# A change to a kernel

A Trainium2 kernel in raw Bass. Each change is traced through the code before it is run; then its result is given, and at the end why.

## The inputs

The reference program's inputs, by name, type and shape:

~~~text
x: float32 [16, 512, 384]
adj: float32 [16, 512, 512]
L0_gnn_Wq: float32 [384, 384]
L0_gnn_bq: float32 [384]
L0_gnn_Wk: float32 [384, 384]
L0_gnn_bk: float32 [384]
L0_gnn_Wv: float32 [384, 384]
L0_gnn_bv: float32 [384]
L0_gnn_beta: float32 []
L1_gnn_Wl: float32 [2, 384, 384]
L1_gnn_bl: float32 [2, 384]
L1_gnn_Ws: float32 [2, 384, 384]
L1_gnn_bs: float32 [2, 384]
L1_gnn_Wr: float32 [2, 384, 384]
L1_gnn_br: float32 [2, 384]
L1_gnn_ln_w: float32 [2, 384]
L1_gnn_ln_b: float32 [2, 384]
~~~

## The kernel

This version passes the check below. Parts that the changes do not touch are left out, as marked.

~~~python
from contextlib import ExitStack
from math import sqrt
import concourse.bass as bass
from concourse import mybir
F32 = mybir.dt.float32
F16 = mybir.dt.float16
ALU = mybir.AluOpType
ACT = mybir.ActivationFunctionType
P = 128
B, N, D = 16, 512, 384
H = 12
HD = D // H
T = N // P
C = D // P
G = P // HD
UNITS = H * T
STEPS = UNITS // G
LAYERS = 2
PT_RING = 6
SP_RING = 3
W_SCALE = 16.0
SCORE_SCALE = 1.0 / (sqrt(HD) * W_SCALE * W_SCALE)
MASKED = -9000000000000000.0 / SCORE_SCALE
TEMPER = 1.0 / sqrt(D)
LN_EPS, CTX_EPS = 1e-5, 1e-12
BIG = 3.0e38
PACK = 16 * 3 * G
WQ, WK, WV = 0, 1, 2
BV, GAIN1, BETA1 = 0, 7, 8
SPLITS = ((0, 0), (0, 1), (1, 0))
def w_mix(layer, mat):
    return 3 + 3 * layer + mat
def b_mix(layer, mat):
    return 1 + 3 * layer + mat
U_SLOTS = (8.5, 9.5, 10.4, 10.6)
U_EXP_SLOTS = (11, 11, 12, 12)
PER = {"v": T, "qk": 2 * C, "h1": C, "xt": C, "gt": C, "u": LAYERS * T, "pr": LAYERS * 3 * T, "wt": LAYERS * T,
       "cx": LAYERS * T, "ot": C}
def side_work(attending, mixing, ahead, lagging=True):
    out = []
    if attending:
        out += [(0, "v", 0, 0), (1, "v", 0, 1), (3, "v", 0, 2), (5, "v", 0, 3), (6, "qk", 0, 4)]
        out += [(24.5, "ot", 0, 0), (36, "ot", 0, 1)]
    if lagging:
        out += [(3.5, "ot", -1, 2)]
    if mixing:
        for layer in range(LAYERS):
            s = 20 * layer
            out += [(7, "xt", -1, d) if layer == 0 else (25, "gt", -1, d) for d in range(C)]
            out += [(s + U_SLOTS[t], "u", -1, T * layer + t) for t in range(T)]
            out += [(s + 11 + p * 3 // 4, "pr", -1, 3 * T * layer + p) for p in range(3 * T)]
            out += [(s + 15 + t, "wt", -1, T * layer + t) for t in range(T)]
            out += [(s + 20 + t, "cx", -1, T * layer + t) for t in range(T)]
    if attending:
        out += [(8, "qk", 0, 5)]
    if ahead:
        out += [(18 + 3 * d / 4, "h1", 1, d) for d in range(C)]
        out += [(22.5, "qk", 1, 0), (24, "qk", 1, 1), (27, "qk", 1, 2), (45, "qk", 1, 3)]
    return sorted(out, key=lambda w: w[0])
def banks(work):
    table, last = {}, {}
    for r, (slot, kind, db, k) in enumerate(work):
        bank = (len(work) - 1 - r) % 3
        table[kind, db, k] = (bank, last.get(bank))
        last[bank] = (kind, db, k)
    return table, last
def build(nc, x, adj, weights, rows, cols, beta, out):
    ctx = ExitStack()
    with ctx:
        def sb(name, shape, dt=F32):
            return ctx.enter_context(nc.sbuf_tensor(name, shape, dt))
        def sem(name):
            return ctx.enter_context(nc.semaphore(name))
        w16 = sb("w16", [P, 9, C, 2, D], F16)
        q_pack = sb("q_pack", [3 * HD, H, N], F16)
        k_pack = sb("k_pack", [3 * HD, H, N], F16)
        qk_split = sb("qk_split", [P, 2, 2, N], F16)
        v_nat = sb("v_nat", [P, T, D])
        h1t = sb("h1t", [P, 2, C, N], F16)
        ht = sb("ht", [P, 2, C, N], F16)
        x_res = sb("x_res", [P, T, D])
        x2 = sb("x2", [P, T, D])
        xn = sb("xn", [P, T, D])
        maskb = sb("maskb", [P, T, N])
        mask_t = sb("mask_t", [P, N])
        adj_mix = sb("adj_mix", [P, T, N])
        sp = sb("sp", [P, SP_RING, N])
        pt = sb("pt", [P, PT_RING, N])
        u_sb = sb("u_sb", [P, T, N])
        wt = sb("wt", [P, 2, T, N], F16)
        wd = sb("wd", [P, 2, 2, T, P], F16)
        h16 = sb("h16", [P, 2, 2, T, D], F16)
        hf = sb("hf", [P, 2, D])
        hs = sb("hs", [P, T, D])
        hr = sb("hr", [P, 2, N])
        o_t = sb("o_t", [P, N])
        o_n = sb("o_n", [P, T, P])
        row_t = sb("row_t", [P, 9, D])
        col_t = sb("col_t", [P, 4, C])
        col16 = sb("col16", [P, 2, C])
        beta_t = sb("beta_t", [P, 2])
        ident = sb("ident", [P, P])
        tri = sb("tri", [P, 2, 2, P], F16)
        neg_max = sb("neg_max", [P, UNITS])
        z_att = sb("z_att", [P, UNITS])
        rz_att = sb("rz_att", [P, UNITS])
        u_stat = sb("u_stat", [P, 7, T])
        ln_st = sb("ln_st", [P, 4, T, 2, 6])
        ln_mv = sb("ln_mv", [P, 4, T, 2])
        ln_ve = sb("ln_ve", [P, 4, T])
        ln_rs = sb("ln_rs", [P, 4, T])
        minus_half = sb("minus_half", [P, T])
        ps_s = ctx.enter_context(nc.psum_tensor("ps_s", [P, 2, N], F32))
        ps_pt = ctx.enter_context(nc.psum_tensor("ps_pt", [P, 2, N], F32))
        ps_o = ctx.enter_context(nc.psum_tensor("ps_o", [P, N], F32))
        ps_side = ctx.enter_context(nc.psum_tensor("ps_side", [P, 3, N], F32))
# ... lines 117 to 146 left out
        xt_hi = sem("xt_hi")
        gt_hi = sem("gt_hi")
        gt_lo = sem("gt_lo")
        u_shift = sem("u_shift")
        u_exp = sem("u_exp")
        u_weighted = sem("u_weighted")
        u_den = sem("u_den")
        u_inv = sem("u_inv")
        u_norm = sem("u_norm")
        u_diag = sem("u_diag")
        pr_hi = sem("pr_hi")
        pr_lo = sem("pr_lo")
        wt_hi = sem("wt_hi")
        wd_ready = sem("wd_ready")
        ln_stat = [sem(f"ln_stat{k}") for k in range(4)]
        ln_aggr = [sem(f"ln_aggr{k}") for k in range(4)]
        ln_eps = [sem(f"ln_eps{k}") for k in range(4)]
        ln_inv = [sem(f"ln_inv{k}") for k in range(4)]
        ln_out = [sem(f"ln_out{k}") for k in range(4)]
        fin_gain = sem("fin_gain")
        fin_pre = sem("fin_pre")
        fin = sem("fin")
        LN1, LN2, CTX0, CTX1 = range(4)
        MOST, REST = range(T - 1), range(T - 1, T)
        GROUPS = {LN1: [range(T)], LN2: [range(T)], CTX0: [MOST, REST], CTX1: [MOST, REST]}
        NCONST = 4
        def later(i):
            return not isinstance(i, int) or i > 0
        def count(eng, value):
            return value if isinstance(value, int) else eng.to_reg(value)
        def packing(w, m, b):
            if w == 1 and m < 2:
                return (packed[w][m], PACK * b) if later(b) else (first_keys[m], PACK)
            return packed[w][m], PACK * (b + 1)
        def nodes(t):
            return slice(P * t, P * t + P)
        def by_tile(dram, i):
            if isinstance(i, int):
                return dram[i].rearrange("(t p) d -> p t d", p=P)
            return dram[bass.ds(i, 1)].rearrange("o (t p) d -> p (o t) d", p=P)
        PRE, FIRST, SECOND, BODY, LAST, TAIL = "pre", "first", "second", "body", "last", "tail"
        WORK = {PRE: [(0, "h1", 1, d) for d in range(C)] + [(0, "qk", 1, k) for k in range(4)],
                FIRST: side_work(True, False, True, False), SECOND: side_work(True, True, True),
                BODY: side_work(True, True, True), LAST: side_work(True, True, False),
                TAIL: side_work(False, True, False)}
        BEFORE = {FIRST: PRE, SECOND: FIRST, BODY: SECOND, LAST: BODY, TAIL: LAST}
        TABLE = {k: banks(w)[0] for k, w in WORK.items()}
        ENDS = {k: banks(w)[1] for k, w in WORK.items()}
        MIXING, AHEAD = (SECOND, BODY, LAST, TAIL), (FIRST, SECOND, BODY)
        def unit(i, n):
            if n >= 0:
                return (i, n) if isinstance(i, int) and i < B or not isinstance(i, int) else None
            return (i - 1, n + UNITS) if later(i) else None
        def bank_of(phase, kind, db, k):
            return TABLE[phase][kind, db, k][0]
        def pieces(phase, slot, kinds):
            return [w for w in WORK[phase] if int(w[0]) == slot and w[1] in kinds]
        STATS_SLOTS = (39, 40, 41, 43)
        MIX_WEIGHT_SLOTS = (3, 7, 11, 15, 19, 23)
        def stage_of(j):
            return j if j < 2 else 2 + j % 2
        def turn_of(j):
            return 1 if j < 2 else j // 2
        def staged(j):
            if j < 2:
                flat = pt[:, :, :].rearrange("p r n -> p (r n)")[:, j * C * D:(j + 1) * C * D]
            else:
                flat = (u_sb, adj_mix)[j % 2][:, :, :].rearrange("p t n -> p (t n)")[:, 0:C * D]
            return flat.rearrange("p (c d) -> p c d", c=C)
        block = ctx.enter_context(nc.Block())
        @block.tensor
        def _(pe):
            def take_bank(phase, i, kind, db, k):
                bank, before = TABLE[phase][kind, db, k]
                shift = 0
                if before is None and phase in BEFORE:
                    before, shift = ENDS[BEFORE[phase]].get(bank), -1
                if before is not None:
                    bk, bdb, bidx = before
                    pe.wait_ge(emptied[bk], PER[bk] * (i + bdb + shift) + bidx + 1)
                return ps_side[:, bank, :]
            def split_product(dst, left, right, chunks):
                last = None
                terms = [(c, a, b) for c in chunks for a, b in SPLITS]
                for n, (c, a, b) in enumerate(terms):
                    last = nc.tensor.matmul(dst, left(c, a), right(c, b), start=(n == 0),
                                            stop=(n == len(terms) - 1))
                return last
            def turn(dst, src, tiles):
                for j in tiles:
                    last = nc.tensor.transpose(dst[:, nodes(j)], src(j), ident[:, :])
                return last
            def piece(phase, i, kind, db, k):
                b = i + db
                dst = take_bank(phase, i, kind, db, k)
                layer = k // (PER[kind] // LAYERS) if kind in ("u", "pr", "wt", "cx") else 0
                if kind == "v":
                    pe.wait_ge(emptied["h1"], PER["h1"] * b + C)
                    if isinstance(b, int) and b == 0:
                        pe.wait_ge(w_lo, 3)
                    last = split_product(dst[:, 0:D], lambda c, a: h1t[:, a, c, nodes(k)],
                                         lambda c, a: w16[:, WV, c, a, :], range(C))
                elif kind == "qk":
                    pe.wait_ge(emptied["h1"], PER["h1"] * b + C)
                    last = split_product(dst, lambda c, a: w16[:, WQ + k % 2, c, a, nodes(k // 2)],
                                         lambda c, a: h1t[:, a, c, :], range(C))
                elif kind in ("h1", "xt", "gt"):
                    ln = {"h1": LN1, "xt": LN2, "gt": CTX0}[kind]
                    pe.wait_ge(ln_out[ln], T * b + T)
                    last = turn(dst, lambda j: xn[:, j, nodes(k)], range(T))
                elif kind == "u":
                    if layer == 0:
                        pe.wait_ge(emptied["xt"], PER["xt"] * b + C)
                    else:
                        pe.wait_ge(gt_hi, C * b + C)
# ... lines 262 to 276 left out
                    pe.wait_ge(u_norm, PER["u"] * b + k + 1)
                    last = turn(dst, lambda j: u_sb[:, k % T, nodes(j)], range(T))
                elif kind == "cx":
                    t = k % T
                    if t == 0:
                        pe.wait_ge(emptied["wt"], PER["wt"] * b + T * (layer + 1))
                        pe.wait_ge(wd_ready, 2 * (PER["wt"] * b + T * (layer + 1)))
                        pe.wait_ge(pr_hi, 2 * LAYERS * T * b + 2 * T * (layer + 1))
                        pe.wait_ge(pr_lo, 2 * LAYERS * T * b + 2 * T * (layer + 1))
                    terms = [(side, c) for c in range(T) for side in range(2)
                             if c == t or (c > t and side == 0) or (c < t and side == 1)]
                    n = 0
                    for side, c in terms:
                        for a, bb in SPLITS:
                            lhs = wd[:, side, a, t, :] if c == t else wt[:, a, c, nodes(t)]
                            last = nc.tensor.matmul(dst[:, 0:D], lhs, h16[:, side, bb, c, :], start=(n == 0),
                                                    stop=(n == 3 * len(terms) - 1))
                            n += 1
                else:
                    pe.wait_ge(o_t_ready, C * b + k + 1)
                    last = turn(dst, lambda j: o_t[:, nodes(j)], range(T))
                last.then_inc(filled[kind], 1)
            def side(phase, i, slot):
                for _, kind, db, k in pieces(phase, slot, PER):
                    piece(phase, i, kind, db, k)
            def scores(i, n):
                m, t, g = n // 16, n // 4 % 4, n % 4
                if n % 16 == 0:
                    for w in range(2):
                        done, due = packing(w, m, i)
                        pe.wait_ge(done, due)
                if n >= 2 or later(i):
                    pe.wait_ge(masked, UNITS * i + n - 1)
                h = G * m + g
                nc.tensor.matmul(ps_s[:, n % 2, :], q_pack[:, h, nodes(t)], k_pack[:, h, :], start=True,
                                 stop=True).then_inc(scored, 1)
            def turn_probs(i, n):
                pe.wait_ge(exped, UNITS * i + n + 1)
                if n >= 2 or later(i):
                    pe.wait_ge(pt_ready, UNITS * i + n - 1)
                turn(ps_pt[:, n % 2, :], lambda j: sp[:, n % SP_RING, nodes(j)], range(T)).then_inc(p_turned, 1)
            def values(i, k):
                m, t = k // T, k % T
                pe.wait_ge(pt_ready, UNITS * i + G * k + G)
                if k == 0:
                    pe.wait_ge(emptied["v"], PER["v"] * i + T)
                if t == 0 and (m > 0 or later(i)):
                    pe.wait_ge(o_t_ready, C * i + m)
                for c in range(T):
                    for g in range(G):
                        last = nc.tensor.matmul(ps_o[HD * g:HD * g + HD, nodes(t)],
                                                v_nat[:, c, P * m + HD * g:P * m + HD * g + HD],
                                                pt[:, (G * k + g) % PT_RING, nodes(c)], start=(c == 0),
                                                stop=(c == T - 1), tile_position=(0, HD * g))
                last.then_inc(pv_done, 1)
            def iteration(phase, i):
                for n in range(UNITS):
                    if n == 2 and unit(i, n - 6):
                        values(i - 1, STEPS - 1)
                    if unit(i, n) and n + 1 < UNITS:
                        scores(i, n + 1)
                    elif phase in AHEAD:
                        scores(i + 1, 0)
                    side(phase, i, n)
                    if n % G == 2 and n > 2 and unit(i, n - 6):
                        values(i, (n - 6) // G)
                    if unit(i, n - 1):
                        turn_probs(*unit(i, n - 1))
            pe.wait_ge(consts, NCONST)
            pe.wait_ge(w_lo, 2)
            side(PRE, -1, 0)
            scores(0, 0)
            iteration(FIRST, 0)
            iteration(SECOND, 1)
            with pe.Fori(2, B - 1) as i:
                iteration(BODY, i)
            iteration(LAST, B - 1)
            iteration(TAIL, B)
        @block.scalar
        def _(act):
            def exps(i, n):
                act.wait_ge(masked, UNITS * i + n + 1)
                nc.scalar.activation(sp[:, n % SP_RING, :], sp[:, n % SP_RING, :], ACT.Exp,
                                     bias=neg_max[:, n:n + 1], scale=-1.0,
                                     accum_out=z_att[:, n:n + 1]).then_inc(exped, 1)
            def take_probs(i, n):
                act.wait_ge(p_turned, UNITS * i + n + 1)
                if n >= PT_RING or later(i):
                    act.wait_ge(pv_done, STEPS * i + (n - PT_RING) // G + 1)
                nc.scalar.activation(pt[:, n % PT_RING, :], ps_pt[:, n % 2, :], ACT.Copy).then_inc(pt_ready, 1)
            def take_output(i, m):
                act.wait_ge(pv_done, STEPS * i + T * (m + 1))
                if m > 0 or later(i):
                    act.wait_ge(filled["ot"], C * i + m)
                nc.scalar.activation(o_t[:, :], ps_o[:, :], ACT.Copy).then_inc(o_t_ready, 1)
            def side(phase, i, slot):
                for _, kind, db, k in pieces(phase, slot, ("h1", "qk", "xt", "gt", "pr", "wt")):
                    b = i + db
                    src = ps_side[:, bank_of(phase, kind, db, k), :]
                    if kind == "pr" and k % (3 * T) >= 2 * T:
                        continue
                    if kind != "pr":
                        act.wait_ge(filled[kind], PER[kind] * b + k + 1)
                    if kind == "h1":
                        nc.scalar.activation(h1t[:, 0, k, :], src, ACT.Relu).then_inc(h1_hi, 1)
                    elif kind == "xt":
                        nc.scalar.activation(ht[:, 0, k, :], src, ACT.Relu).then_inc(xt_hi, 1)
                    elif kind == "qk":
                        w, m = k % 2, k // 2
                        if m > 0:
                            done, due = packing(w, m - 1, b)
                            act.wait_ge(done, due)
                        elif later(b):
                            act.wait_ge(packed[w][C - 1], PACK * b)
                        nc.scalar.activation(qk_split[:, w, 0, :], src, ACT.Identity,
                                             bias=col16[:, w, m:m + 1]).then_inc(qk_hi, 1)
                    elif kind == "gt":
                        if k > 1 or later(b):
                            act.wait_ge(gt_lo, C * b + max(k - 1, 0))
                            act.wait_ge(gt_hi, C * b + max(k - 1, 0))
                        nc.scalar.activation(hr[:, k % 2, :], src, ACT.Relu, bias=col_t[:, 3, k:k + 1],
                                             scale=col_t[:, 2, k:k + 1]).then_inc(emptied["gt"], 1)
                    elif kind == "pr":
                        mat, t = (k % (3 * T)) // T, k % T
                        act.wait_ge(emptied["pr"], PER["pr"] * b + k + 1)
                        nc.scalar.activation(h16[:, mat, 0, t, :], hf[:, k % 2, :], ACT.Copy).then_inc(pr_hi, 1)
                    else:
                        t = k % T
                        nc.scalar.activation(wt[:, 0, :, nodes(t)], src.rearrange("p (c q) -> p c q", c=T),
                                             ACT.Copy).then_inc(wt_hi, 1)
            def exp_mix(b, layer, t):
                k0 = PER["u"] * b + T * layer
                act.wait_ge(filled["u"], k0 + T)
                act.wait_ge(u_shift, k0 + t + 1)
                nc.scalar.activation(u_sb[:, t, :], u_sb[:, t, :], ACT.Exp, bias=u_stat[:, 6, t:t + 1],
                                     scale=TEMPER, accum_out=u_stat[:, 1, t:t + 1]).then_inc(u_exp, 1)
            def weight_hi(j):
                act.wait_ge(w_loaded[stage_of(j)], 16 * turn_of(j))
                nc.scalar.activation(w16[:, j, :, 0, :], staged(j), ACT.Copy, scale=W_SCALE).then_inc(w_hi, 1)
            def iteration(phase, i):
                for n in range(UNITS):
                    if unit(i, n):
                        exps(i, n)
                    if unit(i, n - 2):
                        take_probs(*unit(i, n - 2))
                    if n == 2 and unit(i, n - 6):
                        take_output(i - 1, C - 1)
                    if n in (19, 35) and unit(i, n):
                        take_output(i, n // 16 - 1)
                    if phase == FIRST and n in MIX_WEIGHT_SLOTS:
                        weight_hi(3 + MIX_WEIGHT_SLOTS.index(n))
                    for layer in range(LAYERS):
                        for t in range(T):
                            if phase in MIXING and n - 20 * layer == U_EXP_SLOTS[t]:
                                exp_mix(i - 1, layer, t)
                    side(phase, i, n)
            act.wait_ge(consts, NCONST)
            for j in range(3):
                weight_hi(j)
            act.wait_ge(w_lo, 2)
            side(PRE, -1, 0)
            iteration(FIRST, 0)
            iteration(SECOND, 1)
            with act.Fori(2, B - 1) as i:
                iteration(BODY, i)
            iteration(LAST, B - 1)
            iteration(TAIL, B)
        @block.vector
        def _(dve):
            def mask_scores(i, n):
                t = n // 4 % 4
                if n < G * T and n % G == 0:
                    dve.wait_ge(mask_ready, T * i + t + 1)
                if n >= SP_RING or later(i):
                    dve.wait_ge(p_turned, UNITS * i + n - SP_RING + 1)
                due = count(dve, UNITS * i + n + 1)
                dve.wait_ge(consts, NCONST)
                dve.wait_ge(scored, due)
                nc.vector.tensor_tensor_reduce(sp[:, n % SP_RING, :], ps_s[:, n % 2, :], maskb[:, t, :],
                                               -SCORE_SCALE, BIG, ALU.add, ALU.min,
                                               neg_max[:, n:n + 1]).then_inc(masked, 1)
            def make_mask(b, t):
                dve.wait_ge(mask_loaded[t], 16 * (b + 1))
                if t > 0 or later(b):
                    dve.wait_ge(mask_ready, T * b + t)
                nc.vector.tensor_scalar(mask_t[:, :], maskb[:, t, :], 0.0, MASKED, ALU.is_le,
                                        ALU.mult).then_inc(mask_half, 1)
                dve.wait_ge(mask_half, T * b + t + 1)
                nc.vector.scalar_tensor_tensor(out=maskb[:, t, :], in0=maskb[:, t, :], scalar=beta_t[:, 1:2],
                                               in1=mask_t[:, :], op0=ALU.mult, op1=ALU.add).then_inc(mask_ready, 1)
            def normalise_output(i, m):
                n0 = 16 * m
                dve.wait_ge(exped, UNITS * i + n0 + 16)
                nc.vector.reciprocal(rz_att[:, n0:n0 + 16], z_att[:, n0:n0 + 16]).then_inc(rz_ready, 1)
            def stats(ln, src, t, part=0):
                nc.vector.bn_stats(ln_st[:, ln, t, part, :], src).then_inc(ln_stat[ln], 1)
            def aggregate(ln, b, tiles=range(T)):
                parts = 2 if ln == LN2 else 1
                due = count(dve, parts * (T * b + tiles[-1] + 1))
                dve.wait_ge(consts, NCONST)
                dve.wait_ge(ln_stat[ln], due)
                for t in tiles:
                    nc.vector.bn_aggr(ln_mv[:, ln, t, :],
                                      ln_st[:, ln, t, 0:parts, :].rearrange("p a s -> p (a s)")).then_inc(ln_aggr[ln], 1)
            def normalise(ln, b, src, tiles=range(T)):
                dve.wait_ge(ln_inv[ln], len(GROUPS[ln]) * b + 1 + (tiles[0] == T - 1))
                for t in tiles:
                    nc.vector.tensor_scalar(xn[:, t, :], src[:, t, :], ln_mv[:, ln, t, 0:1], ln_rs[:, ln, t:t + 1],
                                            ALU.subtract, ALU.mult).then_inc(ln_out[ln], 1)
            def side(phase, i, slot):
                for _, kind, db, k in pieces(phase, slot, PER):
# ... lines 488 to 490 left out
                    if kind == "v":
                        if isinstance(b, int) and b == 0 and k == 0:
                            dve.wait_ge(rows_loaded, 16)
                        if later(b) and k == 0:
                            dve.wait_ge(pv_done, STEPS * b)
                        dve.wait_ge(filled["v"], PER["v"] * b + k + 1)
                        nc.vector.scalar_tensor_tensor(out=v_nat[:, k, :], in0=src[:, 0:D], scalar=1.0 / W_SCALE,
                                                       in1=row_t[:, BV, :], op0=ALU.mult,
                                                       op1=ALU.add).then_inc(emptied["v"], 1)
                    elif kind == "qk":
                        w, m = k % 2, k // 2
                        dve.wait_ge(qk_hi, PER["qk"] * b + k + 1)
                        nc.vector.scalar_tensor_tensor(out=qk_split[:, w, 1, :], in0=src, scalar=col16[:, w, m:m + 1],
                                                       in1=qk_split[:, w, 0, :], op0=ALU.add,
                                                       op1=ALU.subtract).then_inc(emptied["qk"], 1)
                    elif kind in ("h1", "xt"):
                        dst, hi = (h1t, h1_hi) if kind == "h1" else (ht, xt_hi)
# ... lines 508 to 534 left out
                                                       in1=row_t[:, b_mix(layer, mat), :], op0=ALU.mult,
                                                       op1=ALU.add).then_inc(emptied["pr"], 1)
                    elif kind == "wt":
                        t = k % T
                        dve.wait_ge(wt_hi, PER["wt"] * b + k + 1)
                        nc.vector.tensor_tensor(wt[:, 1, :, nodes(t)], src.rearrange("p (c q) -> p c q", c=T),
                                                wt[:, 0, :, nodes(t)], ALU.subtract).then_inc(emptied["wt"], 1)
                    elif kind == "cx":
                        t = k % T
                        if t == 0:
                            dve.wait_ge(u_diag, PER["u"] * b + T * (layer + 1))
                            dve.wait_ge(emptied["pr"], PER["pr"] * b + 3 * T * (layer + 1))
                        dve.wait_ge(filled["cx"], PER["cx"] * b + k + 1)
                        nc.vector.scalar_tensor_tensor(out=xn[:, t, :], in0=hs[:, t, :], scalar=u_stat[:, 5, t:t + 1],
                                                       in1=src[:, 0:D], op0=ALU.mult,
                                                       op1=ALU.add).then_inc(emptied["cx"], 1)
                        dve.wait_ge(emptied["cx"], PER["cx"] * b + k + 1)
                        stats(CTX0 + layer, xn[:, t, :], t)
                    else:
                        dve.wait_ge(rz_ready, C * b + k + 1)
                        if k > 0 or later(b):
                            dve.wait_ge(x_res_ready, C * b + k)
                        dve.wait_ge(filled["ot"], PER["ot"] * b + k + 1)
                        nc.vector.tensor_tensor(o_n[:, :, :].rearrange("p t (g e) -> p (t g) e", g=G),
                                                src.rearrange("p (a e) -> p a e", e=HD),
                                                rz_att[:, 16 * k:16 * k + 16].unsqueeze(2).to_broadcast([P, 16, HD]),
                                                ALU.mult).then_inc(emptied["ot"], 1)
            def between(phase, i, slot):
                mixing, ahead, b = phase in MIXING, phase in AHEAD, i - 1
                if mixing:
                    if slot == 5:
                        dve.wait_ge(x_res_ready, C * b + C)
                        for t in range(T):
                            stats(LN2, x_res[:, t, D - P:D], t, 1)
                    if slot == 5.5:
                        aggregate(LN2, b)
                    if slot == 6:
                        if later(b):
                            dve.wait_ge(fin, T * b)
                        normalise(LN2, b, x_res)
                    for layer in range(LAYERS):
                        s = slot - 20 * layer
                        k0 = PER["u"] * b + T * layer
                        for t in [t for t in range(T) if s == U_EXP_SLOTS[t] + 0.5]:
                            if layer == 0 and t == 0:
                                dve.wait_ge(adj_loaded, 16 * (b + 1))
                            dve.wait_ge(u_exp, k0 + t + 1)
                            nc.vector.tensor_tensor_reduce(u_sb[:, t, :], u_sb[:, t, :], adj_mix[:, t, :], 1.0, 0.0,
                                                           ALU.mult, ALU.add,
                                                           u_stat[:, 2, t:t + 1]).then_inc(u_weighted, 1)
                        if s == 13:
                            dve.wait_ge(u_weighted, k0 + T)
                            nc.vector.scalar_tensor_tensor(out=u_stat[:, 3, :], in0=u_stat[:, 1, :], scalar=1e-10,
                                                           in1=u_stat[:, 2, :], op0=ALU.mult,
                                                           op1=ALU.add).then_inc(u_den, 1)
                            dve.wait_ge(u_den, LAYERS * b + layer + 1)
                            nc.vector.reciprocal(u_stat[:, 4, :], u_stat[:, 3, :]).then_inc(u_inv, 1)
                        if s in (16, 17):
                            for t in (2 * (s - 16), 2 * (s - 16) + 1):
                                dve.wait_ge(u_norm, k0 + t + 1)
                                nc.vector.tensor_tensor_reduce(mask_t[:, nodes(t)], u_sb[:, t, nodes(t)], ident[:, :], 1.0, 0.0,
                                                               ALU.mult, ALU.add,
                                                               u_stat[:, 5, t:t + 1]).then_inc(u_diag, 1)
                    for ln, s in ((CTX0, slot - 20), (CTX1, slot - 40)):
                        if s == 2.5:
                            aggregate(ln, b, MOST)
                        if s == 3.5:
                            aggregate(ln, b, REST)
                            normalise(ln, b, xn, MOST)
                        if s == 4:
                            normalise(ln, b, xn, REST)
                    if slot in (45, 46, 47, 47.5):
                        t = (45, 46, 47, 47.5).index(slot)
                        if t == 0:
                            dve.wait_ge(x2_saved, 16 * (b + 1))
                        dve.wait_ge(fin_pre, T * b + t + 1)
                        nc.vector.scalar_tensor_tensor(out=x2[:, t, :], in0=xn[:, t, :], scalar=0.0,
                                                       in1=x2[:, t, :], op0=ALU.max,
                                                       op1=ALU.add).then_inc(fin, 1)
                if phase != TAIL and slot in STATS_SLOTS:
                    if slot == STATS_SLOTS[0]:
                        dve.wait_ge(x_res_ready, C * i + C - 1)
                    t = STATS_SLOTS.index(slot)
                    stats(LN2, x_res[:, t, 0:D - P], t)
                if phase != TAIL and slot == 8:
                    make_mask(i, T - 1)
                if slot % 16 == 2 and unit(i, slot - 6):
                    before, first = unit(i, slot - 6)
                    normalise_output(before, first // 16)
                if ahead:
                    if slot in range(11, 11 + T):
                        if slot == 11:
                            dve.wait_ge(x1_loaded, 16 * (i + 2))
                        stats(LN1, xn[:, slot - 11, :], slot - 11)
                    if slot == 14.5:
                        aggregate(LN1, i + 1)
                    if slot == 16.5:
                        normalise(LN1, i + 1, xn, range(T // 2))
                    if slot == 17.5:
                        normalise(LN1, i + 1, xn, range(T // 2, T))
                    if slot == 38 and mixing:
                        dve.wait_ge(u_diag, PER["u"] * b + PER["u"])
                    if slot in (38, 42, 46):
                        make_mask(i + 1, (slot - 38) // 4)
            def weight_lo(j):
                dve.wait_ge(w_hi, j + 1)
                nc.vector.scalar_tensor_tensor(out=w16[:, j, :, 1, :], in0=staged(j), scalar=W_SCALE,
                                               in1=w16[:, j, :, 0, :], op0=ALU.mult,
                                               op1=ALU.subtract).then_inc(w_lo, 1)
            def iteration(phase, i):
                for n in range(UNITS):
                    if unit(i, n) and n + 1 < UNITS:
                        mask_scores(i, n + 1)
                    elif phase in AHEAD:
                        mask_scores(i + 1, 0)
                    if phase == FIRST and n in MIX_WEIGHT_SLOTS:
                        weight_lo(3 + MIX_WEIGHT_SLOTS.index(n))
                    between(phase, i, n)
                    side(phase, i, n)
                    between(phase, i, n + 0.5)
            dve.wait_ge(const_dma, 32)
            nc.vector.tensor_scalar(col16[:, :, :], col_t[:, 0:2, :], W_SCALE, None, ALU.mult).then_inc(consts, 1)
            nc.vector.tensor_scalar(beta_t[:, 1:2], beta_t[:, 0:1], 1.0 / SCORE_SCALE, None,
                                    ALU.mult).then_inc(consts, 1)
            dve.wait_ge(x1_loaded, 16)
            for t in range(T):
                stats(LN1, xn[:, t, :], t)
            aggregate(LN1, 0)
            normalise(LN1, 0, xn)
            for j in range(3):
                weight_lo(j)
            side(PRE, -1, 0)
            for t in range(T - 1):
                make_mask(0, t)
            mask_scores(0, 0)
            iteration(FIRST, 0)
            iteration(SECOND, 1)
            with dve.Fori(2, B - 1) as i:
                iteration(BODY, i)
            iteration(LAST, B - 1)
            iteration(TAIL, B)
        @block.gpsimd
        def _(pool):
            def inverse_root(ln, b, tiles=range(T)):
                due = count(pool, T * b + tiles[-1] + 1)
                pool.wait_ge(consts, NCONST)
                pool.wait_ge(ln_aggr[ln], due)
                rows_of = slice(tiles[0], tiles[-1] + 1)
                nc.gpsimd.tensor_scalar(ln_ve[:, ln, rows_of], ln_mv[:, ln, rows_of, 1],
                                        LN_EPS if ln in (LN1, LN2) else CTX_EPS, 1.0, ALU.add,
                                        ALU.mult).then_inc(ln_eps[ln], 1)
                pool.wait_ge(ln_eps[ln], len(GROUPS[ln]) * b + 1 + (tiles[0] == T - 1))
                nc.gpsimd.tensor_tensor(ln_rs[:, ln, rows_of], ln_ve[:, ln, rows_of], minus_half[:, rows_of],
                                        ALU.pow).then_inc(ln_inv[ln], 1)
            def side(phase, i, slot):
                for _, kind, db, k in pieces(phase, slot, ("gt", "pr", "wt", "ot")):
                    b = i + db
                    if kind == "gt":
                        if k % 2 == 0:
                            continue
                        pool.wait_ge(gt_hi, C * b + k + 1)
                        nc.gpsimd.tensor_tensor(ht[:, 1, k, :], hr[:, k % 2, :], ht[:, 0, k, :],
                                                ALU.subtract).then_inc(gt_lo, 1)
                    elif kind == "pr":
                        layer, mat, t = k // (3 * T), (k % (3 * T)) // T, k % T
                        if mat == 2:
                            continue
                        pool.wait_ge(pr_hi, 2 * T * LAYERS * b + 2 * T * layer + T * mat + t + 1)
                        nc.gpsimd.tensor_tensor(h16[:, mat, 1, t, :], hf[:, k % 2, :], h16[:, mat, 0, t, :],
                                                ALU.subtract).then_inc(pr_lo, 1)
                    elif kind == "wt":
                        t = k % T
                        pool.wait_ge(emptied["wt"], PER["wt"] * b + k + 1)
                        for above in range(2):
                            nc.gpsimd.tensor_tensor(wd[:, above, :, t, :], wt[:, :, t, nodes(t)], tri[:, above, :, :],
                                                    ALU.mult).then_inc(wd_ready, 1)
                    else:
                        if k == 0:
                            pool.wait_ge(xr_loaded, 16 * (b + 1))
                        pool.wait_ge(emptied["ot"], C * b + k + 1)
                        nc.gpsimd.tensor_tensor(x_res[:, :, nodes(k)], x_res[:, :, nodes(k)], o_n[:, :, :],
                                                ALU.add).then_inc(x_res_ready, 1)
            def between(phase, i, slot):
                mixing, ahead, b = phase in MIXING, phase in AHEAD, i - 1
                if mixing:
                    for at, ln, tiles in ((5, LN2, range(T)), (22, CTX0, MOST), (23, CTX0, REST), (42, CTX1, MOST),
                                          (43, CTX1, REST)):
# ... lines 722 to 742 left out
            def iteration(phase, i):
                for n in range(UNITS):
                    side(phase, i, n)
                    between(phase, i, n)
# ... lines 747 to 758 left out
            for m in range(2):
                pool.wait_ge(emptied["qk"], 2 * m + 2)
                for r, half in enumerate((0, 1, 0)):
                    for g in range(G):
# ... lines 763 to 771 left out
        def _(sp_q):
            def pack(b, k):
                w, m = k % 2, k // 2
                due = count(sp_q, PER["qk"] * b + k + 1)
                sp_q.wait_ge(consts, NCONST)
                sp_q.wait_ge(emptied["qk"], due)
                if later(b):
                    due = count(sp_q, UNITS * (b - 1) + 16 * (m + 1))
# ... lines 780 to 787 left out
            def load_mask(b, t):
                src = by_tile(adj, b)[:, t, :]
                if later(b):
                    due = count(sp_q, UNITS * (b - 1) + 16 * (C - 1) + G * (t + 1))
                    sp_q.wait_ge(consts, NCONST)
                    sp_q.wait_ge(masked, due)
                sp_q.dma_start(maskb[:, t, :], src).then_inc(mask_loaded[t], 16)
            def iteration(phase, i):
                mixing, ahead, b = phase in MIXING, phase in AHEAD, i - 1
                for slot in range(UNITS):
                    if phase != TAIL:
                        if slot == 0:
                            load_mask(i, T - 1)
                    if mixing and slot == 6:
                        if later(b):
                            due = count(sp_q, 16 * b)
# ... lines 804 to 809 left out
                    if phase != TAIL and slot == 6:
                        src = by_tile(x, i)
                        if mixing:
                            due = count(sp_q, 16 * (b + 1))
                            sp_q.wait_ge(consts, NCONST)
# ... lines 815 to 819 left out
                    if ahead and slot == 7:
                        src = by_tile(x, i + 1)
                        if mixing:
                            due = count(sp_q, C * b + C)
                            sp_q.wait_ge(consts, NCONST)
# ... lines 825 to 830 left out
                    if phase != TAIL and slot == 34:
                        src = by_tile(adj, i)
                        if mixing:
                            due = count(sp_q, PER["u"] * b + PER["u"])
                            sp_q.wait_ge(consts, NCONST)
# ... lines 836 to 843 left out
                    if phase != TAIL and slot == 9:
                        for k in (4, 5):
                            pack(i, k)
                    for _, kind, db, k in pieces(phase, slot, ("qk",)):
                        if db == 1:
                            pack(i + 1, k)
                    if mixing and slot == UNITS - 1:
                        dst = by_tile(out, b)
                        due = count(sp_q, T * b + T)
# ... lines 853 to 855 left out
            def load_weight(j):
                if j >= 4:
                    sp_q.wait_ge(w_lo, j - 1)
                sp_q.dma_start(staged(j), weights[j].rearrange("(c p) n -> p c n", p=P)).then_inc(
                    w_loaded[stage_of(j)], 16)
# ... lines 861 to 881 left out
def kernel(**inputs):
# ... lines 883 to 903 left out
    args = {k: nc.dram_tensor(f"in_{k}", v.shape, _mybir.dt.from_np(v.dtype), kind="ExternalInput").ap()
            for k, v in arrays.items()}
    out = nc.dram_tensor("out_0", (B, N, D), _mybir.dt.float32, kind="ExternalOutput").ap()
# ... lines 907 to 910 left out
~~~

## The check

Each version is built for the chip and then run in the instruction-level simulator with its race detector on. The run must end, and the outputs must be finite and agree with the reference within bounds. A version can fail by a data race, a semaphore race, a deadlock, NaN or inf, wrong values, a read of memory that it has not written, or a refusal by the build. The simulator fills memory that was never written with NaN and refuses most reads of bytes that still belong to an earlier tile. The race detector takes semaphore waits and drains, with what follows from them, as order. Queue order serves between TensorE's matmuls and transposes, except in the row-tile case below; on another engine it does not order a compute instruction's write after an earlier compute instruction's read, whatever the distance. It also counts as data races, when nothing orders them, two engines on one PSUM bank and 32-partition quadrant, reads included; two matmuls from different row tiles of one tiling mode into one bank and quadrant; and two Pool instructions in which different Q7 cores both read or both write the same 16 partitions, the cores being counted from each operand's start partition. A wait on an engine's compute instruction covers its earlier compute instructions. Most reads of SBUF or PSUM bytes last written under another tensor's name are refused, padding included.

## Change 1, to the kernel above

~~~diff
--- before.py
+++ after.py
@@ -39,7 +39,7 @@
 def side_work(attending, mixing, ahead, lagging=True):
     out = []
     if attending:
-        out += [(0, "v", 0, 0), (1, "v", 0, 1), (3, "v", 0, 2), (5, "v", 0, 3), (6, "qk", 0, 4)]
+        out += [(1, "qk", 0, 4)] + [(3 + t, "v", 0, t) for t in range(T)]
         out += [(24.5, "ot", 0, 0), (36, "ot", 0, 1)]
     if lagging:
         out += [(3.5, "ot", -1, 2)]
@@ -55,7 +55,7 @@
         out += [(8, "qk", 0, 5)]
     if ahead:
         out += [(18 + 3 * d / 4, "h1", 1, d) for d in range(C)]
-        out += [(22.5, "qk", 1, 0), (24, "qk", 1, 1), (27, "qk", 1, 2), (45, "qk", 1, 3)]
+        out += [(22.5, "qk", 1, 0), (24, "qk", 1, 1), (27, "qk", 1, 2), (46, "qk", 1, 3)]
     return sorted(out, key=lambda w: w[0])
 def banks(work):
     table, last = {}, {}
@@ -201,7 +201,7 @@
             return TABLE[phase][kind, db, k][0]
         def pieces(phase, slot, kinds):
             return [w for w in WORK[phase] if int(w[0]) == slot and w[1] in kinds]
-        STATS_SLOTS = (39, 40, 41, 43)
+        STATS_SLOTS = (37, 38, 41, 42)
         MIX_WEIGHT_SLOTS = (3, 7, 11, 15, 19, 23)
         def stage_of(j):
             return j if j < 2 else 2 + j % 2
@@ -331,15 +331,14 @@
                 last.then_inc(pv_done, 1)
             def iteration(phase, i):
                 for n in range(UNITS):
-                    if n == 2 and unit(i, n - 6):
-                        values(i - 1, STEPS - 1)
                     if unit(i, n) and n + 1 < UNITS:
                         scores(i, n + 1)
                     elif phase in AHEAD:
                         scores(i + 1, 0)
+                    if n % G == 3 and unit(i, n - 7):
+                        graph, first = unit(i, n - 7)
+                        values(graph, first // G)
                     side(phase, i, n)
-                    if n % G == 2 and n > 2 and unit(i, n - 6):
-                        values(i, (n - 6) // G)
                     if unit(i, n - 1):
                         turn_probs(*unit(i, n - 1))
             pe.wait_ge(consts, NCONST)
@@ -419,10 +418,9 @@
                         exps(i, n)
                     if unit(i, n - 2):
                         take_probs(*unit(i, n - 2))
-                    if n == 2 and unit(i, n - 6):
-                        take_output(i - 1, C - 1)
-                    if n in (19, 35) and unit(i, n):
-                        take_output(i, n // 16 - 1)
+                    if n % 16 == 3 and unit(i, n - 7):
+                        graph, first = unit(i, n - 7)
+                        take_output(graph, first // 16)
                     if phase == FIRST and n in MIX_WEIGHT_SLOTS:
                         weight_hi(3 + MIX_WEIGHT_SLOTS.index(n))
                     for layer in range(LAYERS):
@@ -589,8 +587,8 @@
                                                            op1=ALU.add).then_inc(u_den, 1)
                             dve.wait_ge(u_den, LAYERS * b + layer + 1)
                             nc.vector.reciprocal(u_stat[:, 4, :], u_stat[:, 3, :]).then_inc(u_inv, 1)
-                        if s in (16, 17):
-                            for t in (2 * (s - 16), 2 * (s - 16) + 1):
+                        if s in (18, 19):
+                            for t in (2 * (s - 18), 2 * (s - 18) + 1):
                                 dve.wait_ge(u_norm, k0 + t + 1)
                                 nc.vector.tensor_tensor_reduce(mask_t[:, nodes(t)], u_sb[:, t, nodes(t)], ident[:, :], 1.0, 0.0,
                                                                ALU.mult, ALU.add,
@@ -632,10 +630,10 @@
                         normalise(LN1, i + 1, xn, range(T // 2))
                     if slot == 17.5:
                         normalise(LN1, i + 1, xn, range(T // 2, T))
-                    if slot == 38 and mixing:
+                    if slot == 40 and mixing:
                         dve.wait_ge(u_diag, PER["u"] * b + PER["u"])
-                    if slot in (38, 42, 46):
-                        make_mask(i + 1, (slot - 38) // 4)
+                    if slot in (40, 43, 46):
+                        make_mask(i + 1, (slot - 40) // 3)
             def weight_lo(j):
                 dve.wait_ge(w_hi, j + 1)
                 nc.vector.scalar_tensor_tensor(out=w16[:, j, :, 1, :], in0=staged(j), scalar=W_SCALE,
~~~

### Trace

1. The hunks, in order.
- `side_work`, attending: "qk" 4 moves from slot 6 to 1; "v" 0..3 from slots 0, 1, 3, 5 to 3, 4, 5, 6. This changes the order of `WORK` and so the `ps_side` banks.
- `side_work`, ahead: "qk" (1, 3) moves from 45 to 46.
- `STATS_SLOTS`: (39,40,41,43) becomes (37,38,41,42); touches `x_res` reads and `ln_st`.
- PE `iteration`: `values` moves from n%4==2 to n%4==3 (before `side`), unit n-7; touches `ps_o`, `pv_done`.
- ACT `iteration`: `take_output` at n%16==3, unit n-7; touches `o_t`, `o_t_ready`.
- DVE: `u_diag` reductions from s 16, 17 to 18, 19; scratch `mask_t`.
- DVE: `make_mask` for the next graph from 38, 42, 46 to 40, 43, 46, the `u_diag` wait from 38 to 40.

2. PE `values`. With n=3, `unit(i,-4)` is `(i-1,44)`, so k=11: the last step of the earlier graph. At n=7, first=0, k=0; at n=47, first=40, k=10. Each k runs once. In FIRST, i=0, `later(0)` is false and n=3 gives None. In TAIL, i=B=16, n=3 gives (15,44), and n=7 gives `unit(16,0)`, None since `i < B` fails. `values(i,k)` needs `pt_ready >= 48i+4k+4`, i.e. probability 4k+3. ACT makes that in slot n'=4k+5; PE transposes it at slot 4k+4. PE calls at slot 4k+7, so the producers are earlier on both queues.

3. The PT ring. `take_probs(i,n)` for n>=6 waits `pv_done >= 12i+(n-6)//4+1`. For n=10, 12i+2: step k=1, issued by PE at slot 11. ACT makes n=10 at its slot 12. For n=6..9, k=0 at PE slot 7, ACT slots 8..11. PE at slot 7 before `values(0)` needs `scores(i,8)` with `masked >= 48i+7`, unit 6. Does DVE's unit 6 need something later? It waits `p_turned >= 48i+4` (unit 3, PE slot 4). Fine. Slot reuse is safe: prob n=6 overwrites prob 0, used by k=0; n=9 overwrites prob 3, also k=0; n=10 overwrites prob 4, k=1. For n<6 with later(i), (n-6)//4 is -2 for n=0,1, giving 12i-1, step 10 of the earlier graph; the entries overwritten are probs 42, 43 (k=10). For n=2..5, 12i: k=11. `take_probs(i,2)` sits at ACT slot 4, and k=11 at PE slot 3 needs prob 47, made at ACT slot 1 (n-2=-1). No cycle.

4. `take_output` at n=3: first=44, 44//16=2, graph i-1, m=2, waits `pv_done >= 12(i-1)+12`. At n=19, first=12, m=0, `pv_done >= 12i+4`: k=3 at PE slot 19. At n=35, first=28, m=1, k=7 at PE slot 35. Within PE slot 19, `values` precedes `side`. Then `values(i,4)` at PE slot 23 waits `o_t_ready >= 3i+1`, ACT slot 19. ACT's slot-19 exps needs unit 19 masked, DVE slot 18. ACT's `filled["ot"]` wait: m=0 needs 3i, "ot" (-1,2) at PE slot 3; m=1 needs 3i+1, PE slot 24; m=2 needs 3i+2, PE slot 36. All earlier.

5. "ot" (-1,2) at slot 3, PE: `o_t_ready >= 3(i-1)+3`, produced by ACT slot 3, which needs `values(i-1,11)` at PE slot 3 before `side`. ACT slot 3 first runs `exps(i,3)` needing masked unit 3 (DVE slot 2) and `take_probs(i,1)` needing `p_turned` unit 1 (PE slot 2). PE's order inside slot 3, from the sort: "v" 0 at 3, then "ot" at 3.5. No wait runs backward.

6. Does "v" k=0 now close a cycle or race? DVE's "v" 0 for i later waits `pv_done >= 12i`, i.e. k=11 of the earlier graph; PE issues that at slot 3 before `side`. DVE slot 3 first calls `mask_scores(i,4)`, which needs `scored` (PE slot 3, before `values`) and `p_turned >= 48i+2` (PE slot 2). The `v_nat` overwrite is ordered by that wait. PE slot 7 `values(i,0)` waits `emptied["v"] >= 4i+4`; v3 is filled at PE slot 6, emptied in DVE slot 6. Before it in DVE slot 6: `mask_scores(i,7)` (PE slot 6 scores, p_turned unit 4 at slot 5), `between(i,6)` normalise LN2.

7. That LN2 chain deserves numbers. DVE slot 5 waits `x_res_ready >= 3b+3`: pool adds after `emptied["ot"]` of (-1,2), DVE slot 3. Slot 5.5 aggregate, pool slot 5 `inverse_root`, DVE slot 6 normalise, waiting `ln_inv`. Pool has no dependence on PE slot 6. "xt" at PE slot 7 follows. PE side at slot 6 formerly held "qk" 4; now "v" 3. Closed by order.

8. "qk" 4 at slot 1: w=0, m=2. ACT waits `packing(0,1,b)`: `packed[0][1] >= PACK*(b+1)`, packing of qk (1,2), emitted in the previous phase slot 27. Available. Then SP `pack(i,4)` still at slot 9, waiting `emptied["qk"] >= 6b+5`. But `qk_split[:,0]` is next written by (1,0) at slot 22, which waits `packed[0][2] >= PACK*b` for the next b; that packing is at SP slot 9. Good. Order of the qk counter per graph: 0,1,2,3 ahead, then 4, 5: 46 then next slot 1, 8. The "v" (b=0) wait `w_lo >= 3` stays on PE; qk uses WQ, WK, covered by `w_lo >= 2`.
"qk" 4 also reads `h1t`; it waits `emptied["h1"]`, and `h1t` is rewritten at slots 18+, after v3 and qk 5. The rewrite's guard in DVE/ACT: ACT's `h1` waits `filled["h1"]`, a PE increment behind v3 on PE's queue, covering earlier matmuls.

9. Does moving (1,3) to 46 delay `scores(i+1,...)`? Head group m=0 needs `packed[0][0]`, and `packed[1][0]` or `first_keys`; m=1 at n=16 of the next graph needs `packed[1][1]`. qk 3: ACT waits `packing(1,0,b)`, from (1,1) at 24, SP slot 24. SP `pack` for k=3 waits `scored >= 48(b-1)+32` for m=1 (K rows of the earlier graph, heads 4..7): fulfilled by unit 31. At SP slot 46, before slot-47 output store. Next SP slot 0 `load_mask(i,3)` waits `masked >= 48(i-1)+48`. Order on SP unchanged except 45 to 46. Closed.

10. Banks. `banks` assigns (len-1-r)%3 and a predecessor per bank, and PE waits on `emptied[bk]` with shift. That wait is a count, valid if each kind's order in the list equals its index order. The lists: v 0..3, qk 4,5, pr, u unchanged. The danger is a cycle: a piece's predecessor three ranks back must be emptied early. Start of BODY: r0 "qk" 4 (1), then v0 (3), "ot"2 (3.5), v1 (4), v2 (5), v3 (6), xt0..2 (7), then (8) qk5, u0 (8.5). v1 waits on qk4 emptied, v2 on v0, v3 on ot2, xt0 on v1. DVE empties v1 at slot 4, ot2 at slot 3. No forward need.
End: PE's "cx" of layer 1 at 40..43, qk3 at 46; before them wt at 35..38. qk4 of the next phase waits three back: ENDS last bank entries, at ranks -3..-1: cx2, cx3, qk3. Rank -3 is cx (42). DVE empties it in slot 42. BEFORE[BODY]=SECOND has the same list, so BODY's own carry agrees. LAST lacks ahead work, but the ranks end-aligned: its first entry's bank is (len-1)%3, and `ENDS[BODY]` handles whichever bank. Its first pieces might name a newer predecessor, e.g. qk3 emptied in DVE slot 46. qk4 at PE slot 1 even so waits backward. FIRST: PRE ends with qk 0..3, all emptied in PRE.

11. `u_diag` at s 18, 19: reads `u_sb[:,t]` and writes `mask_t`. Layer 0: slots 18, 19; layer 1: 38, 39. Consumer "cx" t=0 on DVE waits `u_diag >= 8b+4(layer+1)` at slot 20/40; `between(39)` precedes `side(40)`. Then who overwrites `u_sb`? Layer 1's U values begin at slot 28.5 on DVE, same queue. That step leaves the write after read: the layer-1 writer of `u_sb` is in lines left out, but DVE's "cx" wait on `u_diag` at slot 20 (and 40) precedes slot 28 (and the next graph's slot 8), so a DVE write there is ordered.

12. Is `mask_t` raced, given that DVE queue order does not cover write after read? Its writers: `make_mask(i,3)` at slot 8, `u_diag` at 18, 19, 38, 39, `make_mask(i+1,0..2)` at 40, 43, 46. Slot 8 to 18: `mask_scores(i,12)` at slot 11 waits `mask_ready >= 4i+4`. Slot 19 to 38: the "cx" wait at 20. Slot 39 to 40: `dve.wait_ge(u_diag, PER["u"] * b + PER["u"])` moved along to 40. 40 to 43 to 46 to 8: `mask_ready >= T*b+t`. The four tiles of one layer write disjoint columns. `u_stat[:,5]` read by layer 0's "cx" is fenced by the waits on `emptied["cx"]`.

13. `make_mask(i+1,1)` at slot 43: its load waits `masked >= 48i+40`, DVE has done unit 44 by then; t=2 at 46 needs 44. The later slots only loosen this. The SP slots of those loads are in lines left out.

14. `STATS_SLOTS` 37: waits `x_res_ready >= 3i+2`. Pool's second add follows `emptied["ot"]` 3i+2 in DVE slot 36, `side` before `between(37)`. PE's "ot" 1 at slot 36 needs `take_output` at ACT 35, which needs `values(i,7)` at PE 35. Pool at slot 36 handles "ot" first, since sorting is stable and "ot" is appended before "pr" and "wt". The wait is met from slots up to 36. `ln_st` of LN2 was read at 5.5; the `ln_inv` wait at slot 6 follows through Pool's `ln_aggr` wait. The columns read, 0..255, exclude the third add.

15. One unseen point: in FIRST, ACT at slot 1 waits `packed[0][1]`, whose first increment is in the partly left out prologue. `load_weight(5)` waits `w_lo >= 4`, made at DVE slot 3, so a pack queued behind it would hang; the printed lines do not show such an order, and no verdict rests on it.

16. Weighing: every moved read keeps its counted wait, and every new wait looks to an earlier slot or to an earlier call in the same slot. The riskiest new access is DVE's write of `v_nat` at slot 3 against `values(i-1,11)` on PE in that slot; `dve.wait_ge(pv_done, STEPS * b)` closes it, and PE issuing `values` before `side` keeps it from hanging. The forecast is a pass, with the unseen prologue as the main doubt.

Verdict before the run: it passes the check (chance of passing: 86 in 100).

### Result

The version passed the check.

## Why change 1 passed

A near version deadlocked:

~~~text
DeadlockException: Deadlock detected!
simulate(): machine quiescent with 45 timeline(s) still parked — deadlock:
  core 0 I-10587: parked on SemWait { wait: SyncWait { sync_type: semaphore, id: 138, ant_name: Some("x_res_ready"), wait_mode: sem_ge_imm, wait_value: Some(3), wait_reg: None }, receive_overhead_ns: 0 }
  core 0 I-5907: parked on SemWait { wait: SyncWait { sync_type: semaphore, id: 131, ant_name: Some("masked"), wait_mode: sem_ge_imm, wait_value: Some(51), wait_reg: None }, receive_overhead_ns: 8 }
[cut]
~~~

From that version to this one:

~~~diff
--- before.py
+++ after.py
@@ -40,5 +40,5 @@
     out = []
     if attending:
-        out += [(0, "v", 0, 0), (1, "v", 0, 1), (3, "v", 0, 2), (5, "v", 0, 3), (6, "qk", 0, 4)]
+        out += [(1, "qk", 0, 4)] + [(3 + t, "v", 0, t) for t in range(T)]
         out += [(24.5, "ot", 0, 0), (36, "ot", 0, 1)]
     if lagging:
@@ -56,5 +56,5 @@
     if ahead:
         out += [(18 + 3 * d / 4, "h1", 1, d) for d in range(C)]
-        out += [(22.5, "qk", 1, 0), (24, "qk", 1, 1), (27, "qk", 1, 2), (45, "qk", 1, 3)]
+        out += [(22.5, "qk", 1, 0), (24, "qk", 1, 1), (27, "qk", 1, 2), (46, "qk", 1, 3)]
     return sorted(out, key=lambda w: w[0])
 def banks(work):
~~~

The tightest place is the move of `values` for the previous graph's last step to PE slot 3, because DVE's first "v" piece waits `dve.wait_ge(pv_done, STEPS * b)`. In this version `[(3 + t, "v", 0, t) for t in range(T)]` puts that wait in DVE slot 3. By then DVE has called `mask_scores(i,1)` to `mask_scores(i,4)`. PE's slot-3 `scores(i, 4)` needs `masked` at 48i+3, made in DVE slot 1. PE then issues `values(i-1,11)` before `side`, so the count 12i can arrive.

The near version kept "v" 0 at slot 0. For i=1, DVE would stop in slot 0 on `pv_done` 12 after `mask_scores(1,1)`, with `masked` at 50. PE reaches slot 3, where `scores(1, 4)` needs 48+4-1=51, ahead of the `values(0,11)` that would bring 12. The message prints `masked` ... `Some(51)`, though it names no engine, and ACT's `exps(1, 2)` waits for the same count. The wait on `x_res_ready` 3 likely follows: graph 0's third add needs `take_output(0,2)`, which needs the same step. The message does not print the `pv_done` wait, so that half comes from the code. The rule is the code's own: each queue stops at an unmet wait, and these two queues would wait on each other.

On a chip. No chip run of this version is shown, and a pass in the simulator leaves that open.

The trace in hindsight. The forecast was right. Steps 6 and 16 decided it: they name the slot-3 `v_nat` write, its `pv_done` wait and the issue of `values` before `side`.

Step 10 is false in "qk4 of the next phase waits three back: ENDS last bank entries, at ranks -3..-1". BODY has 70 pieces, so its first has bank 69%3=0, the bank of the last piece, and its predecessor is qk3 of slot 46, one back, not cx2. The wait still looks backward, so the conclusion stands.

Step 11 (the `u_sb` writer), step 13 (the SP slots of the mask loads) and step 15 (the prologue pack) rested on left-out lines. The pass settles that none of them fails in this run.

To carry over. When a consumer such as `values` moves to a later slot, check every overwrite that waits on its count: that wait must not come before the same engine has issued what the consumer's queue needs to reach it.
